# A change to a kernel

A Trainium2 kernel in raw Bass. Each change is traced through the code before it is run; then its result is given, and at the end why.

## The inputs

From the reference program:

~~~python
kernel_name = 'mk_flamingo_gated_d2_seqx_r4_4772d9'
~~~

The reference program's inputs, by name, type and shape:

~~~text
x: float32 [2, 1024, 256]
ctx_1024: float32 [2, 64, 256]
g_xattn: float32 [2]
g_ffn: float32 [2]
L0_xattn_Wq: float32 [256, 256]
L0_xattn_bq: float32 [256]
L0_xattn_Wk: float32 [256, 256]
L0_xattn_bk: float32 [256]
L0_xattn_Wv: float32 [256, 256]
L0_xattn_bv: float32 [256]
L0_ffn_gate_w: float32 [256, 16]
L0_ffn_w1: float32 [16, 256, 128]
L0_ffn_w3: float32 [16, 256, 128]
L0_ffn_w2: float32 [16, 128, 256]
L1_xattn_W: float32 [256, 512]
L1_xattn_b: float32 [256]
L1_ffn_w1_w: float32 [1024, 256]
L1_ffn_w1_s: float32 [1024]
L1_ffn_w2_w: float32 [1024, 256]
L1_ffn_w2_s: float32 [1024]
L1_ffn_h1_w: float32 [1024, 1024]
L1_ffn_h1_s: float32 [1024]
L1_ffn_h2_w: float32 [1024, 1024]
L1_ffn_h2_s: float32 [1024]
L1_ffn_w3_w: float32 [256, 1024]
L1_ffn_w3_s: float32 [256]
~~~

## The kernel

This version passes the check below. Parts that the changes do not touch are left out, as marked.

~~~python
from contextlib import ExitStack
import concourse.bass as bass
from concourse import mybir
F32 = mybir.dt.float32
F32R = mybir.dt.float32r
I32 = mybir.dt.int32
U32 = mybir.dt.uint32
F16 = mybir.dt.float16
ALU = mybir.AluOpType
ACT = mybir.ActivationFunctionType
AX = mybir.AxisListType
P = 128
D = 256
DK = D // P
T = 2048
NT = T // P
TG = 4
GN = TG * P
NG = NT // TG
NB = 2
KEYS = 64
E = 16
H = 128
TOPK = 2
F = 1024
FK = F // P
PANEL = 512
NPAN = FK + 2 * 2 * FK + DK * FK * P // PANEL
# ... lines 29 to 31 left out
LATE = 16
C_BQ, C_BK, C_S1, C_S2, C_H1, C_H2, C_N = 0, 2, 4, 12, 20, 28, 36
R_BV, R_B1, R_S3, R_G, R_N = 0, 256, 512, 768, 772
# ... lines 35 to 40 left out
class Chain:
    def __init__(self, eng, sem):
        self.eng, self.sem, self.n = eng, sem, 0
    def __call__(self, ins):
        self.n += 1
        ins.then_inc(self.sem, 1)
    def done(self):
        self.eng.wait_ge(self.sem, self.n)
    def restart(self):
        self.done()
        self.eng.sem_clear(self.sem)
        self.n = 0
def flamingo_kernel(nc, x, ctxT, cols, rows, wq, wkT, wvT, gate, experts, w1T, w2T, panels, consts, identity, out):
    with ExitStack() as ctx:
# ... lines 55 to 65 left out
        def sem(name):
            return ctx.enter_context(nc.semaphore(name))
        Wr, w_end = place("Wr", [P, NPAN * PANEL], F32R)
# ... lines 69 to 74 left out
        X, _ = place("X", [P, NT, D])
        xt_off = at[0]
        xTh, _ = place("xTh", [P, DK, GN], F32R)
# ... lines 78 to 81 left out
        xn, _ = place("xn", [P, TG, D])
        y2, _ = place("y2", [P, TG, D])
        stage, _ = place("stage", [P, 2, PANEL])
        wlo_off = at[0]
        Wlo, _ = place("Wlo", [P, 2, PANEL], F32R)
        W1h, _ = place("W1h", [P, DK, D], F32R)
        W1l, _ = place("W1l", [P, DK, D], F32R)
        ident, _ = place("ident", [P, P])
        colv, _ = place("colv", [P, C_N])
        tg, _ = place("tg", [P, 4])
        w3s, _ = place("w3s", [P, D])
        crow, _ = place("crow", [P, NB, D])
        stats, _ = place("stats", [P, TG, 6])
        LN = 4
# ... lines 96 to 101 left out
        ones, _ = place("ones", [1, P])
# ... lines 103 to 106 left out
        diff, _ = place("diff", [P, NPAN])
# ... lines 108 to 112 left out
            def put(name, shape, dt=F32):
                size = 2 if dt == F16 else 4
                for n in shape[1:]:
                    size *= n
                offset = top[0]
                top[0] += size + -size % 32
                assert top[0] <= end, (name, top[0], end)
                return nc.alloc_sbuf_tensor_at(name, shape, dt, offset=offset)
            return put
        e_off = w_end - 4 * LATE * PANEL
        put = over(e_off, b_end)
        EH, EL = put("EH", [P, E * EXP_COLS], F32R), put("EL", [P, E * EXP_COLS], F32R)
        put = over(w_off, e_off)
        r_off = w_off
        Wq, WkT, WvT, W2T = (put(n, [P, DK, D]) for n in ("Wq", "WkT", "WvT", "W2T"))
        route_end = w_off + 4 * 4 * DK * D
        rowv = put("rowv", [1, R_N])
# ... lines 130 to 132 left out
        xa = put("xa", [P, 2, TG, D])
        ctxTs = put("ctxTs", [P, DK, P])
# ... lines 135 to 138 left out
        V = put("V", [KEYS, NB, D])
        csum = put("csum", [P, DK * NB])
        xb = put("xb", [P, NG, TG, D])
        NES = 4
        ES = put("ES", [P, NES, EXP_COLS])
        put = over(xt_off, sg_off)
        xaT, xbT = put("xaT", [P, DK, GN]), put("xbT", [P, DK, GN])
        put = over(sg_off, xn_off)
        pr = put("pr", [P, 2, TG, KEYS])
        pT = put("pT", [KEYS, GN])
        mx, den, coef = (put(n, [P, TG]) for n in ("mx", "den", "coef"))
        put = over(xn_off, wlo_off)
        W1s = put("W1s", [P, DK, D])
        cmean = put("cmean", [P, DK * NB, P])
        ones128 = put("ones128", [P, P])
        put = over(r_off, route_end)
        lt = put("lt", [P, NT, E])
        eq = put("eq", [P, TOPK, E, NT])
        both = put("both", [P, E, NT])
# ... lines 158 to 160 left out
        put = over(row_off, xa_off)
        blk_eq = put("blk_eq", [1, NBLK, E])
        put = over(xa_off, xa_off + 8 * TG * D)
# ... lines 164 to 168 left out
        posf, prow, pblk = (put(n, [P, TOPK * NT]) for n in ("posf", "prow", "pblk"))
        cnti, prowi = put("cnti", [P, E], U32), put("prowi", [P, TOPK * NT], U32)
        ohb = put("ohb", [P, TOPK, NT, NBLK], F16)
        esum = put("esum", [1, NBLK])
# ... lines 173 to 178 stand in the diff
        bxh, bxl = put("bxh", [P, 2, DK, P], F32R), put("bxl", [P, 2, DK, P], F32R)
# ... lines 180 to 195 stand in the diff
        pe_setup, act_setup, dve_setup = sem("pe_setup"), sem("act_setup"), sem("dve_setup")
        dve_flag, act_pan, dve_pan = sem("dve_flag"), sem("act_pan"), sem("dve_pan")
        pool_late = sem("pool_late")
        ln_var, ln_rstd, ln_done = ([sem(f"{n}{i}") for i in range(LN)] for n in ("ln_var", "ln_rstd", "ln_done"))
        pe_xaT, act_xaT, pe_s, dve_s, act_p = (sem(n) for n in ("pe_xaT", "act_xaT", "pe_s", "dve_s", "act_p"))
        dve_den, pe_pT, act_pT, pe_o, dve_x1 = (sem(n) for n in ("dve_den", "pe_pT", "act_pT", "pe_o", "dve_x1"))
        pe_xbT, act_xbT, dve_res = sem("pe_xbT"), sem("act_xbT"), sem("dve_res")
        pe_lg, dve_lt, act_lt, dve_both, pe_rank = (sem(n) for n in ("pe_lg", "dve_lt", "act_lt", "dve_both", "pe_rank"))
        dve_oh, pe_perm, dve_perm = sem("dve_oh"), sem("pe_perm"), sem("dve_perm")
        b_tx, b_xh, b_xl, b_gu, b_si, b_h, b_th, b_hh, b_hl, b_y, b_ye = (sem(f"b_{n}") for n in (
            "tx", "xh", "xl", "gu", "si", "h", "th", "hh", "hl", "y", "ye"))
        f_pe, f_act, f_h, f_hh, f_hl = ([sem(f"{k}{s}") for s in range(FK)] for k in
                                        ("f_pe", "f_act", "f_h", "f_hh", "f_hl"))
        f_w3, f_w3r = [sem("f_w3a"), sem("f_w3b")], sem("f_w3r")
        f_out, f_dma = sem("f_out"), sem("f_dma")
        n_x2, n_T, n_h3, n_l3, n_row, n_p1, n_T4, n_h4, n_l4 = (sem(n) for n in (
            "n_x2", "n_T", "n_h3", "n_l3", "n_row", "n_p1", "n_T4", "n_h4", "n_l4"))
        lo_ready, lo_used = sem("lo_ready"), sem("lo_used")
# ... lines 214 to 219 left out
        def blocks(eng, turn, last, before=None):
# ... lines 221 to 229 left out
                    turn(4 * j + c, c)
            for i in range(first + 4 * count, last + 1):
# ... lines 232 to 237 stand in the diff
            return Wlo[:, w % 2, :]
        def hold(eng, i):
            if not isinstance(i, int):
                eng.sem_inc(held, 1)
        def tiles(g):
            return lambda j: X[:, bass.ds(g * TG + j, 1), :].rearrange("p a d -> p (a d)")
        def group(g):
            return X[:, bass.ds(g * TG, TG), :]
        @block.sync
        def _(eng):
# ... lines 248 to 251 left out
            eng.dma_start(X[:, 0:TG, :], x_tiles[:, 0:TG, :]).then_inc(dma_x, 16)
            for dst, src in ((ctxTs, ctxT), (WkT, wkT), (Wq, wq), (WvT, wvT), (gw, gate), (W2T, w2T), (W1s, w1T)):
                eng.dma_start(dst[:, :, :], src.rearrange("(k p) n -> p k n", p=P)).then_inc(dma_w, 16)
            for dst, src in ((colv, cols), (rowv, rows), (ident, identity), (kc, consts)):
                eng.dma_start(dst[:, :], src).then_inc(dma_w, 16)
            for g in range(1, NG):
                eng.wait_ge(dma_x, 16 * g)
                eng.dma_start(X[:, g * TG:(g + 1) * TG, :], x_tiles[:, g * TG:(g + 1) * TG, :]).then_inc(dma_x, 16)
            for e in range(NES):
                load_expert(e)
            for b in range(2):
                eng.dma_start(stage[:, b, :], panels[b]).then_inc(dma_pan[b], 16)
# ... lines 264 to 277 stand in the diff
            def ys_blocks(i):
                return ys_dram.rearrange("(b p) d -> b p d", p=P)[i]
# ... lines 280 to 286 stand in the diff
            eng.wait_ge(pool_flag, 1)
            general = eng.value_load(flag[0:1, 0:1], min_val=0, max_val=1)
            with eng.If(general == 1):
                eng.wait_ge(pool_late, LATE)
                with eng.Fori(0, NG) as g:
                    with eng.Fori(0, NPAN // 2) as j:
                        for b in range(2):
                            eng.wait_ge(lo_ready, g * NPAN + 2 * j + (b + 1))
                            eng.dma_start(stage[:, b, :], panels[2 * j + b]).then_inc(dma_pan[b], 16)
# ... lines 296 to 298 left out
        def _(eng):
# ... lines 300 to 306 left out
            own.done()
            eng.memset(flagf[:, :], 0.0).then_inc(pool_const, 1)
# ... lines 309 to 315 stand in the diff
                                  ALU.mult).then_inc(ln_rstd[which], 1)
            done = [0]
            def split_low(n):
                for e in range(done[0], min(E, done[0] + n)):
                    eng.wait_ge(act_eh, e + 1)
                    eng.tensor_tensor(EL[:, e * EXP_COLS:(e + 1) * EXP_COLS], ES[:, e % NES, :],
                                      EH[:, e * EXP_COLS:(e + 1) * EXP_COLS].bitcast(F32),
                                      ALU.subtract).then_inc(pool_el, 1)
# ... lines 324 to 332 left out
            eng.wait_ge(dve_perm, 1)
# ... lines 334 to 340 left out
            def gather_rows(g):
                if g > 0:
                    eng.wait_ge(n_T4, g)
                for j in range(TG):
                    for r, dst in enumerate((xn, y2)):
# ... lines 346 to 354 stand in the diff
            for b in range(4):
                eng.wait_ge(dma_ys[b], 16 * (NBLK // 4) + 16)
            gather_rows(0)
            eng.wait_ge(dve_flag, 1)
            own(eng.partition_all_reduce(flagf[:, 1:2], flagf[:, 0:1], P, bass.bass_isa.ReduceOp.max))
            own.done()
            eng.tensor_copy(flag[:, :], flagf[:, 1:2]).then_inc(pool_flag, 1)
            eng.wait_ge(pool_flag, 1)
# ... lines 363 to 386 stand in the diff
                add_row(g)
            with eng.If(general == 1):
                eng.wait_ge(act_pan, NPAN)
                eng.wait_ge(pool_late, LATE)
                eng.sem_inc(lo_ready, 2)
                eng.sem_inc(lo_used, 2)
                for g in range(NG):
                    low_panels(g, 0, 2 * FK)
                    if g < NG - 1:
                        front(g + 1)
                    low_panels(g, 2 * FK, 4 * FK)
# ... lines 398 to 409 stand in the diff
                own(eng.bn_aggr(mv[:, which, j, :], stats[:, j, :]))
            own.done()
            if not (isinstance(g, int) and g == 0):
                eng.wait_ge(ln_rstd[which], 2 * g)
            own(eng.tensor_scalar(nmean[:, which, :], mv[:, which, :, 0], -1.0, None, ALU.mult))
            own.done()
            eng.tensor_scalar(veps[:, which, :], mv[:, which, :, 1], EPS, None, ALU.add).then_inc(ln_var[which], 1)
        def normalise(eng, src, dst, which, g):
            eng.wait_ge(ln_rstd[which], 2 * g + 2)
            hold(eng, g)
# ... lines 420 to 428 stand in the diff
            eng.wait_ge(dma_x, 16)
            statistics(eng, own, tiles(0), 0, 0)
            eng.wait_ge(dma_w, 16 * SETUP_LOADS)
            own(eng.reduce_sum(csum[:, :], ctxTs[:, :, :].rearrange("p k (b n) -> p (k b) n", b=NB), AX.X))
            own(eng.memset(ones128[:, :], 1.0))
# ... lines 434 to 456 stand in the diff
                own(eng.reduce_max(mx[:, :], sc, AX.X))
                own.done()
                eng.tensor_tensor(pr[:, g % 2, :, :], sc, mx[:, :].unsqueeze(2).to_broadcast([P, TG, KEYS]),
                                  ALU.subtract).then_inc(dve_s, 1)
            def weights_sum(g):
                eng.wait_ge(act_p, g + 1)
                own(eng.reduce_sum(den[:, :], pr[:, g % 2, :, :], AX.X))
                own.done()
                own(eng.reciprocal(den[:, :], den[:, :]))
                own.done()
# ... lines 467 to 481 stand in the diff
                    weights_sum(k - 1)
# ... lines 483 to 493 stand in the diff
            c_r, c_b = kc[:, K_R:K_R + P], kc[:, K_B:K_B + NBLK]
            c_e, c_tok, c_seg = kc[:, K_E:K_E + E], kc[:, K_TOK:K_TOK + NT], kc[:, K_SEG:K_SEG + E * NT]
            eng.wait_ge(pe_lg, NG)
            own(eng.reduce_max(mxr[:, :], lg, AX.X))
            own.done()
            eng.tensor_tensor(lt[:, :, :], lg, mxr[:, :].unsqueeze(2).to_broadcast([P, NT, E]),
                              ALU.subtract).then_inc(dve_lt, 1)
# ... lines 501 to 519 left out
            eng.tensor_tensor(both[:, :, :], eq[:, 0, :, :], eq[:, 1, :, :], ALU.add).then_inc(dve_both, 1)
# ... lines 521 to 588 left out
            eng.tensor_copy(perm[:, :], bank[2][:, 0:NBLK]).then_inc(dve_perm, 1)
            def low_x(i, b):
                eng.wait_ge(b_xh, i + 1)
                eng.tensor_tensor(bxl[:, b, :, :], bank[b][:, 0:DK * P].rearrange("p (k n) -> p k n", k=DK),
                                  bxh[:, b, :, :].bitcast(F32), ALU.subtract).then_inc(b_xl, 1)
            def product(i, b):
                eng.wait_ge(b_si, i + 1)
                eng.tensor_tensor(bh[:, b, :], bank[2 + b][:, H:2 * H], bsg[:, b, :], ALU.mult).then_inc(b_h, 1)
            def low_h(i, b):
# ... lines 598 to 606 stand in the diff
                if not whole or i + 1 < NBLK:
                    low_x(i + 1, (c + 1) % 2)
                if not whole or 0 <= i < NBLK:
                    product(i, c % 2)
# ... lines 611 to 619 stand in the diff
            own.done()
# ... lines 621 to 651 stand in the diff
                ins.then_inc(n_l4, 1)
            def ffn(g, more):
                g3 = 3 * g
                for m in range(FK + 1):
                    if m < FK:
                        eng.wait_ge(f_act[m], g3 + 2)
                        eng.scalar_tensor_tensor(sg[:, m % 3, :], bank[2 * (m % 2) + 1][:, :], colv[:, C_S2 + m:C_S2 + m + 1],
                                                 sg[:, m % 3, :], ALU.mult, ALU.mult).then_inc(f_h[m], 1)
                    if m > 0:
                        eng.wait_ge(f_hh[m - 1], g + 1)
                        eng.tensor_tensor(hA[1][:, m - 1, :], sg[:, (m - 1) % 3, :], hA[0][:, m - 1, :].bitcast(F32),
                                          ALU.subtract).then_inc(f_hl[m - 1], 1)
                for layer, h in ((1, hB), (2, hA)):
                    for m in range(FK):
# ... lines 666 to 671 left out
                        eng.tensor_tensor(h[1][:, m, :], sg[:, r, :], h[0][:, m, :].bitcast(F32),
                                          ALU.subtract).then_inc(f_hl[m], 1)
# ... lines 674 to 681 left out
                for q in range(2):
# ... lines 683 to 694 stand in the diff
            x3(0)
# ... lines 696 to 700 left out
        @block.scalar
# ... lines 702 to 709 stand in the diff
                    eng.wait_ge(dma_exp[e % NES], 16 * (e // NES + 1))
                    eng.activation(EH[:, e * EXP_COLS:(e + 1) * EXP_COLS], ES[:, e % NES, :],
                                   ACT.Copy).then_inc(act_eh, 1)
                done[0] += n
            norm(tiles(0), lambda j: xa[:, 0, j, :], 0, 0)
            eng.wait_ge(pe_setup, 1)
# ... lines 716 to 723 stand in the diff
                    ins = eng.activation(dst[:, k, :], bank[b + k][:, :], ACT.Copy)
                    ins.then_inc(done_sem, 1)
            for k in range(NG + 2):
                if k < NG:
                    empty(xaT, 0, pe_xaT, k + 1, act_xaT)
# ... lines 729 to 734 stand in the diff
                    norm(tiles(k + 1), lambda j: xa[:, (k + 1) % 2, j, :], 0, k + 1)
# ... lines 736 to 746 stand in the diff
                eng.wait_ge(b_tx, i + 1)
                eng.activation(bxh[:, b, :, :].rearrange("p k n -> p (k n)"), bank[b][:, 0:DK * P],
                               ACT.Copy).then_inc(b_xh, 1)
# ... lines 750 to 752 left out
            def high_h(i, b):
                eng.wait_ge(b_th, i + 1)
                eng.activation(bhh[:, b, :], bank[4 + b][:, 0:P], ACT.Copy).then_inc(b_hh, 1)
            def rows_out(i, b, c4):
                eng.wait_ge(b_y, i + 1)
# ... lines 758 to 769 stand in the diff
                    high_x(i + 1, (c + 1) % 2)
                if not whole or 0 <= i < NBLK:
                    silu(i, c % 2)
                if not whole or 1 <= i <= NBLK:
# ... lines 774 to 779 left out
            def norm3(g):
                norm(tiles(g), lambda j: xn[:, j, :], 2, g)
            def norm4(g):
                norm(tiles(g), lambda j: xn[:, j, :], 3, g)
# ... lines 784 to 793 stand in the diff
                    if m < FK:
# ... lines 795 to 801 left out
                    if m > 0:
                        eng.wait_ge(f_h[m - 1], g + 1)
                        eng.activation(hA[0][:, m - 1, :], sg[:, (m - 1) % 3, :], ACT.Copy).then_inc(f_hh[m - 1], 1)
# ... lines 805 to 821 left out
                eng.wait_ge(f_out, g + 1)
                eng.dma_start(out_tiles[:, bass.ds(g * TG, TG), :], outb[:, :, :]).then_inc(f_dma, 16)
# ... lines 824 to 832 left out
        def _(eng):
            mm = eng.matmul
            def three(dst, lhs, rhs, first, last):
                mm(dst, lhs[0], rhs[1], start=first, stop=False)
                mm(dst, lhs[1], rhs[0], start=False, stop=False)
                return mm(dst, lhs[0], rhs[0], start=False, stop=last)
            eng.wait_ge(dma_w, 16 * SETUP_LOADS)
            eng.wait_ge(pool_const, 1)
            for d in range(DK):
                for k in range(DK):
# ... lines 843 to 861 stand in the diff
                    mm(bank[4][:, c * P:(c + 1) * P], Wq[:, k, c * P:(c + 1) * P], kT[:, k, :], start=k == 0, stop=k == DK - 1)
# ... lines 863 to 871 stand in the diff
                b = g // (NG // NB)
                eng.wait_ge(act_xaT, 2 * g + 2)
                eng.wait_ge(dve_s, g)
                mm(bank[2][:, 0:TG * KEYS], ones[:, :], qkrow[:, b, :, :].rearrange("p t n -> p (t n)"),
# ... lines 876 to 882 left out
            def attend(g):
                b = g // (NG // NB)
                eng.wait_ge(act_pT, g + 1)
# ... lines 886 to 894 stand in the diff
                    t = g * TG + j
                    for k in range(DK):
# ... lines 897 to 924 stand in the diff
            mm(bank[0][:, 0:E * NT], kc[:, K_TRI:K_TRI + P], rhs, start=True, stop=True)
            mm(bank[1][:, 0:E * NT], ones128[:, :], rhs, start=True, stop=True).then_inc(pe_rank, 1)
            eng.wait_ge(dve_oh, TOPK)
            for n in range(TOPK * NT):
                ins = mm(bank[2][:, 0:NBLK], ohr[:, n, :], ohb[:, n // NT, n % NT, :], start=n == 0, stop=n == TOPK * NT - 1)
# ... lines 930 to 935 left out
            def x_columns(i, b, c4):
                eng.wait_ge(dma_xg[c4 % 4], 16 * (i // 4) + 16 if isinstance(i, int) else 4 * (i - c4) + 16 * (c4 // 4) + 16)
# ... lines 938 to 962 left out
            def pe_block(i, c):
                whole = isinstance(i, int)
# ... lines 965 to 970 left out
                if not whole or 2 <= i <= NBLK + 1:
                    down(i - 2, c % 2, offsets[c % 4])
            offsets = []
            eng.wait_ge(dve_perm, 1)
# ... lines 975 to 984 stand in the diff
                    dst = bank[6 + j // 2][:, (j % 2) * D:(j % 2 + 1) * D]
# ... lines 986 to 995 stand in the diff
                def low_part(count):
                    w = panel[0]
                    panel[0] += 1
                    eng.wait_ge(lo_ready, g * NPAN + (w + 3))
                    return Wlo[:, w % 2, :]
                for m in range(FK):
# ... lines 1002 to 1010 left out
                    for u in range(2):
                        dst = bank[2 * (m % 2) + u][:, :]
# ... lines 1013 to 1021 left out
                for layer, h in ((1, hA), (2, hB)):
                    if layer == 2:
                        eng.wait_ge(pool_late, LATE)
                    for m in range(FK):
# ... lines 1026 to 1051 left out
                            T3(g + 1)
                        if more and layer == 2 and m == 1:
# ... lines 1054 to 1060 stand in the diff
                                      (2, [FK - 1]), (3, range(FK))):
                        for k in chunks:
                            if j == 0:
                                eng.wait_ge(f_hl[k], g3 + 3 + 1)
                            w = Wr[:, base + k * D:base + (k + 1) * D]
                            dst = bank[4 + j // 2][:, (j % 2) * D:(j % 2 + 1) * D]
# ... lines 1067 to 1070 left out
                else:
                    for k in range(FK):
# ... lines 1073 to 1076 left out
                        for j in range(TG):
                            dst = bank[4 + j // 2][:, (j % 2) * D:(j % 2 + 1) * D]
# ... lines 1079 to 1092 left out
            eng.wait_ge(act_pan, NPAN)
# ... lines 1094 to 1151 left out
~~~

## The check

Each version is built for the chip and then run in the instruction-level simulator with its race detector on. The run must end, and the outputs must be finite and agree with the reference within bounds. A version can fail by a data race, a semaphore race, a deadlock, NaN or inf, wrong values, a read of memory that it has not written, or a refusal by the build. The simulator fills memory that was never written with NaN and refuses most reads of bytes that still belong to an earlier tile.

## Change 1, to the kernel above

~~~diff
--- before.py
+++ after.py
@@ -173,6 +173,7 @@
         put = over(xt_off, sg_off)
         ohr = put("ohr", [P, TOPK * NT, P], F16)
         kc = nc.alloc_sbuf_tensor_at("kc", [P, K_N], F32, offset=wlo_off)
+        STAGES = 4
         xg = nc.alloc_sbuf_tensor_at("xg", [P, 4, D], F32, offset=xn_off)
         yb = nc.alloc_sbuf_tensor_at("yb", [P, 4, D], F32, offset=xn_off + 4 * TG * D)
         put = over(xt_off, sg_off)
@@ -180,16 +181,17 @@
         bhh, bhl = put("bhh", [P, 2, H], F32R), put("bhl", [P, 2, H], F32R)
         put = over(sg_off, xn_off)
         bsg, bh = put("bsg", [P, 2, H]), put("bh", [P, 2, H])
+        stage2 = put("stage2", [P, STAGES - 2, PANEL])
         outb = nc.alloc_sbuf_tensor_at("outb", [P, TG, D], F32, offset=bl_off)
         hA = [Ah[:, :].rearrange("p (k t) -> p k t", k=FK), Al[:, :].rearrange("p (k t) -> p k t", k=FK)]
         hB = [Bh[:, :].rearrange("p (k t) -> p k t", k=FK), Bl[:, :].rearrange("p (k t) -> p k t", k=FK)]
         bank = [psum(f"bank{i}") for i in range(8)]
         dma_x, dma_w, held = sem("dma_x"), sem("dma_w"), sem("held")
-        dma_pan = [sem("dma_pan0"), sem("dma_pan1")]
+        dma_pan = [sem(f"dma_pan{b}") for b in range(4)]
         dma_exp = [sem(f"dma_exp{b}") for b in range(NES)]
         dma_xb, dma_ys = sem("dma_xb"), [sem(f"dma_ys{b}") for b in range(4)]
         dma_xg = [sem(f"dma_xg{b}") for b in range(4)]
-        dma_yg = sem("dma_yg")
+        dma_yg = [sem(f"dma_yg{j}") for j in range(TG)]
         pool_own, dve_own, act_own = sem("pool_own"), sem("dve_own"), sem("act_own")
         pool_const, pool_flag = sem("pool_const"), sem("pool_flag")
         act_eh, pool_el = sem("act_eh"), sem("pool_el")
@@ -232,6 +234,9 @@
                 if before and i % 4 == 0:
                     before(i)
                 turn(i, i)
+        def panel_stage(c):
+            c %= STAGES
+            return stage[:, c, :] if c < 2 else stage2[:, c - 2, :]
         def panel_place(w):
             if w < NPAN - LATE:
                 return Wr[:, w * PANEL:(w + 1) * PANEL]
@@ -264,14 +269,18 @@
             for g in range(NG):
                 for e in range(NES + 3 * g, NES + 3 * g + 3):
                     load_expert(e)
-                eng.wait_ge(ln_done[1], g + 1)
+                eng.wait_ge(ln_done[1], TG * (g + 1))
                 eng.dma_start(xb_dram.rearrange("(t p) d -> p t d", p=P)[:, g * TG:(g + 1) * TG, :],
                               xb[:, g, :, :]).then_inc(dma_xb, 16)
             def sp_block(i, c):
                 whole = isinstance(i, int)
-                if not whole or 0 <= i < NPAN - 2:
+                if c == -1:
+                    eng.wait_ge(dve_perm, 1)
+                    for b in range(2, STAGES):
+                        eng.dma_start(panel_stage(b), panels[b]).then_inc(dma_pan[b], 16)
+                if not whole or 0 <= i < NPAN - STAGES:
                     eng.wait_ge(dve_pan, i + 1)
-                    eng.dma_start(stage[:, c % 2, :], panels[i + 2]).then_inc(dma_pan[c % 2], 16)
+                    eng.dma_start(panel_stage(c), panels[i + STAGES]).then_inc(dma_pan[c % STAGES], 16)
                 if not whole or i >= 2:
                     eng.wait_ge(b_ye, i - 1)
                     eng.dma_start(ys_blocks(i - 2), yb[:, (c - 2) % 4, :]).then_inc(dma_ys[(c - 2) % 4], 16)
@@ -280,7 +289,7 @@
             blocks(eng, sp_block, NBLK + 1)
             for w in range(LATE):
                 if w < 2:
-                    eng.wait_ge(dve_pan, NPAN - 1 + w)
+                    eng.wait_ge(dve_pan, NPAN - STAGES + 1 + w)
                 else:
                     eng.wait_ge(pool_late, w - 1)
                 eng.dma_start(stage[:, w % 2, :], panels[NPAN - LATE + w]).then_inc(dma_pan[w % 2], 16)
@@ -309,7 +318,7 @@
             def factors(which, g):
                 eng.wait_ge(ln_var[which], g + 1)
                 if not (isinstance(g, int) and g == 0):
-                    eng.wait_ge(ln_done[which], g)
+                    eng.wait_ge(ln_done[which], TG * g)
                 eng.tensor_tensor(rstd[:, which, :], veps[:, which, :], mhalf[:, :], ALU.pow).then_inc(ln_rstd[which], 1)
                 eng.wait_ge(ln_rstd[which], 2 * g + 1)
                 eng.tensor_tensor(nmr[:, which, :], nmean[:, which, :], rstd[:, which, :],
@@ -346,9 +355,9 @@
                         eng.indirect_dma_start(out=dst[:, j, :], out_offset=None, in_=ys_dram,
                                                in_offset=bass.IndirectOffsetOnAxis(
                                                    ap=slots[:, r, g * TG + j:g * TG + j + 1], axis=0)
-                                               ).then_inc(dma_yg, 16)
+                                               ).then_inc(dma_yg[j], 16)
             def add_row(g):
-                eng.wait_ge(ln_done[2], g + 1)
+                eng.wait_ge(ln_done[2], TG * (g + 1))
                 b = g // (NG // NB)
                 eng.tensor_tensor(group(g), group(g), crow[:, b:b + 1, :].to_broadcast([P, TG, D]),
                                   ALU.add).then_inc(n_row, 1)
@@ -363,24 +372,27 @@
             general = eng.value_load(flag[0:1, 0:1], min_val=0, max_val=1)
             def late_panels(first, last):
                 for w in range(first, last):
-                    eng.wait_ge(dma_pan[w % 2], 16 * (NPAN // 2 + w // 2 + 1))
+                    eng.wait_ge(dma_pan[w % 2], 16 * (NPAN // STAGES + w // 2 + 1))
                     eng.tensor_copy(Wr[:, (NPAN - LATE + w) * PANEL:(NPAN - LATE + w + 1) * PANEL],
                                     stage[:, w % 2, :]).then_inc(pool_late, 1)
-            late_panels(0, 4)
+            late_panels(0, 1)
             factors(2, 0)
-            late_panels(4, 6)
+            late_panels(1, 2)
             add_row(0)
-            late_panels(6, 8)
+            late_panels(2, 4)
             factors(3, 0)
-            late_panels(8, LATE)
+            late_panels(4, LATE)
             def low_panels(g, first, last):
                 with eng.Fori(first // 2, last // 2) as j:
                     for b in range(2):
-                        eng.wait_ge(dma_pan[b], (g * (NPAN // 2) + j) * 16 + ((NPAN + LATE) // 2 + 1) * 16)
+                        eng.wait_ge(dma_pan[b], (g * (NPAN // 2) + j) * 16 + (NPAN // STAGES + LATE // 2 + 1) * 16)
                         eng.wait_ge(lo_used, g * NPAN + 2 * j + (b + 1))
                         eng.tensor_tensor(Wlo[:, b, :], stage[:, b, :],
                                           Wr[:, bass.ds((2 * j + b) * PANEL, PANEL)].bitcast(F32),
                                           ALU.subtract).then_inc(lo_ready, 1)
+            def add_residual(g):
+                eng.wait_ge(f_w3r, 2 * g + 3)
+                eng.tensor_tensor(outb[:, :, :], outb[:, :, :], group(g), ALU.add).then_inc(f_out, 1)
             def front(g):
                 gather_rows(g)
                 factors(2, g)
@@ -398,12 +410,18 @@
                     if g < NG - 1:
                         factors(3, g + 1)
                     low_panels(g, 4 * FK, NPAN)
+                    add_residual(g)
             with eng.Else():
-                for g in range(1, NG):
-                    front(g)
-                    factors(3, g)
-        def statistics(eng, own, src, which, g):
+                for g in range(NG):
+                    if g < NG - 1:
+                        front(g + 1)
+                        factors(3, g + 1)
+                    add_residual(g)
+        def statistics(eng, own, src, which, g, make=None):
             for j in range(TG):
+                if make:
+                    make(j)
+                    own.done()
                 own(eng.bn_stats(stats[:, j, :], src(j)))
             own.done()
             for j in range(TG):
@@ -420,9 +438,7 @@
             for j in range(TG):
                 ins = eng.activation(dst(j), src(j), ACT.Identity, bias=nmr[:, which, j:j + 1],
                                      scale=rstd[:, which, j:j + 1])
-                if j < TG - 1:
-                    yield ins
-            ins.then_inc(ln_done[which], 1)
+                ins.then_inc(ln_done[which], 1)
         @block.vector
         def _(eng):
             own = Chain(eng, dve_own)
@@ -434,23 +450,25 @@
             own.done()
             eng.tensor_scalar(cmean[:, :, :], csum[:, :].unsqueeze(2).to_broadcast([P, DK * NB, P]), 1.0 / KEYS, None,
                               ALU.mult).then_inc(dve_setup, 1)
-            own(eng.tensor_copy(W1h[:, :, :], W1s[:, :, :]))
-            own.done()
-            own(eng.tensor_tensor(W1l[:, :, :], W1s[:, :, :], W1h[:, :, :].bitcast(F32), ALU.subtract))
-            own(eng.memset(diff[:, :], 0.0))
             eng.wait_ge(pe_setup, 2)
-            own(eng.tensor_copy(V[:, :, :], bank[1][0:KEYS, :].rearrange("p (b d) -> p b d", b=NB)))
-            eng.wait_ge(pe_setup, 4)
             own(eng.tensor_copy(QK[:, :, :], bank[4][:, 0:DK * P].rearrange("p (k n) -> p k n", k=DK)))
             for b in range(NB):
                 own(eng.tensor_copy(qkrow[:, b, :, :], bank[5][0:1, b * KEYS:(b + 1) * KEYS].unsqueeze(1)
                                     .to_broadcast([1, TG, KEYS])))
-            eng.wait_ge(act_setup, 3)
-            own(eng.tensor_scalar(w3s[:, :], bank[2][:, 0:D], tg[:, 3:4], None, ALU.mult))
-            own(eng.tensor_scalar(crow[:, :, :], bank[3][:, :].rearrange("p (b d) -> p b d", b=NB), tg[:, 1:2], None,
-                                  ALU.mult))
             own.done()
             eng.memset(eoff[:, :], 0).then_inc(dve_setup, 1)
+            def rest_of_setup():
+                eng.wait_ge(pe_setup, 4)
+                own(eng.tensor_copy(V[:, :, :], bank[7][0:KEYS, :].rearrange("p (b d) -> p b d", b=NB)))
+                eng.wait_ge(act_setup, 3)
+                own(eng.tensor_scalar(w3s[:, :], bank[6][:, 0:D], tg[:, 3:4], None, ALU.mult))
+                own(eng.tensor_scalar(crow[:, :, :], bank[3][:, :].rearrange("p (b d) -> p b d", b=NB), tg[:, 1:2],
+                                      None, ALU.mult))
+                own.done()
+                eng.memset(diff[:, :], 0.0).then_inc(dve_setup, 1)
+                own(eng.tensor_copy(W1h[:, :, :], W1s[:, :, :]))
+                own.done()
+                own(eng.tensor_tensor(W1l[:, :, :], W1s[:, :, :], W1h[:, :, :].bitcast(F32), ALU.subtract))
             def scores_shifted(g):
                 eng.wait_ge(pe_s, g + 1)
                 sc = bank[2][:, 0:TG * KEYS].rearrange("p (t n) -> p t n", t=TG)
@@ -467,15 +485,13 @@
                 own(eng.tensor_scalar(coef[:, :], den[:, :], tg[:, 0:1], None, ALU.mult))
                 own.done()
             def attended(g):
-                eng.wait_ge(pe_o, g + 1)
-                for j in range(TG):
+                def make(j):
+                    eng.wait_ge(pe_o, TG * g + j + 1)
                     own(eng.scalar_tensor_tensor(tiles(g)(j), bank[4 + j // 2][:, (j % 2) * D:(j % 2 + 1) * D],
                                                  coef[:, j:j + 1], tiles(g)(j), ALU.mult, ALU.add))
-                own.done()
-                own(eng.memset(mx[:, 0:1], 0.0))
-                own.done()
+                statistics(eng, own, tiles(g), 1, g, make)
             def residual(g):
-                eng.wait_ge(ln_done[1], g + 1)
+                eng.wait_ge(ln_done[1], TG * (g + 1))
                 own(eng.scalar_tensor_tensor(group(g), xb[:, g, :, :], tg[:, 2:3], group(g), ALU.mult, ALU.add))
             for k in range(NG + 2):
                 if 1 <= k <= NG:
@@ -483,11 +499,12 @@
                 if k + 1 < NG:
                     eng.wait_ge(dma_x, 16 * (k + 2))
                     statistics(eng, own, tiles(k + 1), 0, k + 1)
+                if 1 <= k <= NG:
+                    attended(k - 1)
                 if k < NG:
                     scores_shifted(k)
-                if 1 <= k <= NG:
-                    attended(k - 1)
-                    statistics(eng, own, tiles(k - 1), 1, k - 1)
+                if k == 0:
+                    rest_of_setup()
                 if k >= 2:
                     residual(k - 2)
             lg = bank[6][:, 0:NT * E].rearrange("p (t e) -> p t e", t=NT)
@@ -598,9 +615,9 @@
                 eng.wait_ge(b_hh, i + 1)
                 eng.tensor_tensor(bhl[:, b, :], bank[4 + b][:, 0:P], bhh[:, b, :].bitcast(F32),
                                   ALU.subtract).then_inc(b_hl, 1)
-            def check_panel(w, b, rounded):
+            def check_panel(w, c, rounded):
                 eng.wait_ge(act_pan, w + 1)
-                eng.scalar_tensor_tensor(stage[:, b, :], stage[:, b, :], 1.0, rounded.bitcast(F32), ALU.mult,
+                eng.scalar_tensor_tensor(panel_stage(c), panel_stage(c), 1.0, rounded.bitcast(F32), ALU.mult,
                                          ALU.not_equal, accum_out=diff[:, bass.ds(w, 1)]).then_inc(dve_pan, 1)
             def dve_block(i, c):
                 whole = isinstance(i, int)
@@ -611,9 +628,9 @@
                 if not whole or 1 <= i <= NBLK:
                     low_h(i - 1, (c - 1) % 2)
                 if not whole:
-                    check_panel(i, c % 2, Wr[:, bass.ds(i * PANEL, PANEL)])
+                    check_panel(i, c, Wr[:, bass.ds(i * PANEL, PANEL)])
                 elif i in range(NPAN):
-                    check_panel(i, c % 2, panel_place(i))
+                    check_panel(i, c, panel_place(i))
             eng.wait_ge(dve_perm, 1)
             blocks(eng, dve_block, NBLK + 1)
             own(eng.reduce_max(flagf[:, 0:1], diff[:, :], AX.X))
@@ -621,31 +638,32 @@
             eng.tensor_scalar(flagf[:, 0:1], flagf[:, 0:1], 1.0, None, ALU.min).then_inc(dve_flag, 1)
             own.restart()
             def x2(g):
-                eng.wait_ge(dma_yg, 16 * 2 * TG * g + 16 * 2 * TG)
-                for r, src in enumerate((xn, y2)):
-                    for j in range(TG):
+                def make(j):
+                    eng.wait_ge(dma_yg[j], 16 * TOPK * g + 16 * TOPK)
+                    for r, src in enumerate((xn, y2)):
+                        if r:
+                            own.done()
                         w = wtop[:, bass.ds(g * TG + j, 1), r:r + 1].rearrange("p a b -> p (a b)")
                         own(eng.scalar_tensor_tensor(tiles(g)(j), src[:, j, :], w, tiles(g)(j), ALU.mult, ALU.add))
-                    own.done()
-                statistics(eng, own, tiles(g), 2, g)
+                statistics(eng, own, tiles(g), 2, g, make)
             def low3(g):
-                eng.wait_ge(n_h3, g + 1)
                 for k in range(DK):
+                    eng.wait_ge(n_h3, DK * g + k + 1)
                     ins = eng.tensor_tensor(xTl[:, k, :], bank[6 + k][:, :], xTh[:, k, :].bitcast(F32), ALU.subtract)
                     if k < DK - 1:
                         own(ins)
                 ins.then_inc(n_l3, 1)
             def x3(g):
-                eng.wait_ge(n_row, g + 1)
-                eng.wait_ge(n_p1, g + 1)
-                for q in range(2):
-                    rows_ = X[:, bass.ds(g * TG + 2 * q, 2), :].rearrange("p a d -> p (a d)")
-                    own(eng.scalar_tensor_tensor(rows_, bank[6 + q][:, :], tg[:, 1:2], rows_, ALU.mult, ALU.add))
-                own.done()
-                statistics(eng, own, tiles(g), 3, g)
+                def make(j):
+                    if j % 2 == 0:
+                        eng.wait_ge(n_row, g + 1)
+                        eng.wait_ge(n_p1, 2 * g + j // 2 + 1)
+                        rows_ = X[:, bass.ds(g * TG + j, 2), :].rearrange("p a d -> p (a d)")
+                        own(eng.scalar_tensor_tensor(rows_, bank[6 + j // 2][:, :], tg[:, 1:2], rows_, ALU.mult, ALU.add))
+                statistics(eng, own, tiles(g), 3, g, make)
             def low4(g):
-                eng.wait_ge(n_h4, g + 1)
                 for k in range(DK):
+                    eng.wait_ge(n_h4, DK * g + k + 1)
                     ins = eng.tensor_tensor(xTl[:, k, :], bank[6 + k][:, :], xTh[:, k, :].bitcast(F32), ALU.subtract)
                     if k < DK - 1:
                         own(ins)
@@ -683,12 +701,7 @@
                     eng.wait_ge(f_w3[q], g + 1)
                     ins = eng.tensor_tensor(outb[:, 2 * q:2 * q + 2, :], bank[4 + q][:, :].rearrange("p (t d) -> p t d", t=2),
                                             w3s[:, :].unsqueeze(1).to_broadcast([P, 2, D]), ALU.mult)
-                    if q == 0:
-                        own(ins)
-                ins.then_inc(f_w3r, 1)
-                eng.wait_ge(f_w3r, g + 2)
-                own.done()
-                eng.tensor_tensor(outb[:, :, :], outb[:, :, :], group(g), ALU.add).then_inc(f_out, 1)
+                    ins.then_inc(f_w3r, 1)
                 own.restart()
             x2(0)
             low3(0)
@@ -702,8 +715,7 @@
         def _(eng):
             own = Chain(eng, act_own)
             def norm(src, dst, which, g):
-                for ins in normalise(eng, src, dst, which, g):
-                    own(ins)
+                normalise(eng, src, dst, which, g)
             done = [0]
             def split_high(n):
                 for e in range(done[0], min(E, done[0] + n)):
@@ -716,8 +728,6 @@
             for d in range(DK):
                 eng.activation(kT[:, d, :], bank[0][:, d * P:(d + 1) * P], ACT.Identity,
                                bias=colv[:, C_BK + d:C_BK + d + 1]).then_inc(act_setup, 1)
-            eng.wait_ge(pe_setup, 2)
-            eng.activation(tg[:, :], bank[2][:, D:D + 4], ACT.Tanh).then_inc(act_setup, 1)
             def empty(dst, b, ready, n, done_sem):
                 eng.wait_ge(ready, n)
                 for k in range(DK):
@@ -729,6 +739,8 @@
                 if 1 <= k <= NG:
                     eng.wait_ge(pe_pT, k)
                     eng.activation(pT[:, :], bank[3][0:KEYS, :], ACT.Copy).then_inc(act_pT, 1)
+                if k >= 2:
+                    norm(tiles(k - 2), lambda j: xb[:, k - 2, j, :], 1, k - 2)
                 if k + 1 < NG:
                     if k >= 1:
                         eng.wait_ge(pe_xaT, k)
@@ -736,11 +748,12 @@
                 if k < NG:
                     eng.wait_ge(dve_s, k + 1)
                     eng.activation(pr[:, k % 2, :, :], pr[:, k % 2, :, :], ACT.Exp).then_inc(act_p, 1)
+                if k == 0:
+                    eng.wait_ge(pe_setup, 4)
+                    eng.activation(tg[:, :], bank[6][:, D:D + 4], ACT.Tanh).then_inc(act_setup, 1)
                 if k >= 2:
                     empty(xbT, 0, pe_xbT, k - 1, act_xbT)
                 split_high(3)
-                if 1 <= k <= NG:
-                    norm(tiles(k - 1), lambda j: xb[:, k - 1, j, :], 1, k - 1)
             eng.wait_ge(dve_lt, 1)
             eng.activation(lt[:, :, :], lt[:, :, :], ACT.Exp).then_inc(act_lt, 1)
             def high_x(i, b):
@@ -758,12 +771,13 @@
                 eng.wait_ge(dma_ys[c4 % 4], 16 * (i // 4) + 16 if isinstance(i, int) else 4 * (i - c4) + 16 * (c4 // 4) + 16)
                 eng.activation(yb[:, c4 % 4, :], bank[6 + b][:, 0:D], ACT.Copy).then_inc(b_ye, 1)
             def round_panel(w, c):
-                eng.wait_ge(dma_pan[c % 2], 16 * (w // 2) + 16 if isinstance(w, int) else 8 * (w - c) + 16 * (c // 2) + 16)
+                eng.wait_ge(dma_pan[c % STAGES], 16 * (w // STAGES) + 16 if isinstance(w, int)
+                            else 4 * (w - c) + 16 * (c // STAGES) + 16)
                 dst = panel_place(w) if isinstance(w, int) else Wr[:, bass.ds(w * PANEL, PANEL)]
                 if isinstance(w, int) and w >= NPAN - LATE + 2:
                     eng.wait_ge(dve_pan, w - 1)
                 hold(eng, w)
-                eng.activation(dst, stage[:, c % 2, :], ACT.Copy).then_inc(act_pan, 1)
+                eng.activation(dst, panel_stage(c), ACT.Copy).then_inc(act_pan, 1)
             def act_block(i, c):
                 whole = isinstance(i, int)
                 if not whole or i + 1 < NBLK:
@@ -784,10 +798,7 @@
             def high(g, ready, done_sem):
                 eng.wait_ge(ready, g + 1)
                 for k in range(DK):
-                    ins = eng.activation(xTh[:, k, :], bank[6 + k][:, :], ACT.Copy)
-                    if k < DK - 1:
-                        own(ins)
-                ins.then_inc(done_sem, 1)
+                    eng.activation(xTh[:, k, :], bank[6 + k][:, :], ACT.Copy).then_inc(done_sem, 1)
             def ffn(g, more):
                 g3 = 3 * g
                 for m in range(FK + 1):
@@ -843,19 +854,6 @@
                     ins = mm(bank[0][:, d * P:(d + 1) * P], WkT[:, k, d * P:(d + 1) * P], ctxTs[:, k, :],
                              start=k == 0, stop=k == DK - 1)
             ins.then_inc(pe_setup, 1)
-            for b in range(NB):
-                dst = bank[1][0:KEYS, b * D:(b + 1) * D]
-                mm(dst, ones[:, 0:KEYS], rowv[:, R_BV:R_BV + D], start=True, stop=False)
-                for k in range(DK):
-                    mm(dst, ctxTs[:, k, b * KEYS:(b + 1) * KEYS], WvT[:, k, :], start=False, stop=k == DK - 1)
-            mm(bank[2][:, 0:D + 4], ones[:, :], rowv[:, R_S3:R_G + 4], start=True, stop=True).then_inc(pe_setup, 1)
-            eng.wait_ge(dve_setup, 1)
-            for b in range(NB):
-                dst = bank[3][:, b * D:(b + 1) * D]
-                mm(dst, ones[:, :], rowv[:, R_B1:R_B1 + D], start=True, stop=False)
-                for k in range(DK):
-                    ins = mm(dst, cmean[:, k * NB + b, :], W2T[:, k, :], start=False, stop=k == DK - 1)
-            ins.then_inc(pe_setup, 1)
             eng.wait_ge(act_setup, 2)
             for c in range(DK):
                 for k in range(DK):
@@ -863,9 +861,23 @@
             for k in range(DK):
                 ins = mm(bank[5][0:1, 0:P], colv[:, C_BQ + k:C_BQ + k + 1], kT[:, k, :], start=k == 0, stop=k == DK - 1)
             ins.then_inc(pe_setup, 1)
-            def transposes(src, b, sem_done):
-                for k in range(DK):
-                    for j in range(TG):
+            def rest_of_setup():
+                for b in range(NB):
+                    dst = bank[7][0:KEYS, b * D:(b + 1) * D]
+                    mm(dst, ones[:, 0:KEYS], rowv[:, R_BV:R_BV + D], start=True, stop=False)
+                    for k in range(DK):
+                        mm(dst, ctxTs[:, k, b * KEYS:(b + 1) * KEYS], WvT[:, k, :], start=False, stop=k == DK - 1)
+                mm(bank[6][:, 0:D + 4], ones[:, :], rowv[:, R_S3:R_G + 4], start=True, stop=True).then_inc(pe_setup, 1)
+                for b in range(NB):
+                    dst = bank[3][:, b * D:(b + 1) * D]
+                    mm(dst, ones[:, :], rowv[:, R_B1:R_B1 + D], start=True, stop=False)
+                    for k in range(DK):
+                        ins = mm(dst, cmean[:, k * NB + b, :], W2T[:, k, :], start=False, stop=k == DK - 1)
+                ins.then_inc(pe_setup, 1)
+            def transposes(src, b, which, g, sem_done):
+                for j in range(TG):
+                    eng.wait_ge(ln_done[which], TG * g + j + 1)
+                    for k in range(DK):
                         ins = eng.transpose(bank[b + k][:, j * P:(j + 1) * P], src[:, j, k * P:(k + 1) * P], ident[:, :])
                 ins.then_inc(sem_done, 1)
             def scores(g):
@@ -886,9 +898,8 @@
                 if g > 0:
                     eng.wait_ge(ln_var[1], g)
                 for j in range(TG):
-                    ins = mm(bank[4 + j // 2][:, (j % 2) * D:(j % 2 + 1) * D], pT[:, j * P:(j + 1) * P], V[:, b, :],
-                             start=True, stop=True)
-                ins.then_inc(pe_o, 1)
+                    mm(bank[4 + j // 2][:, (j % 2) * D:(j % 2 + 1) * D], pT[:, j * P:(j + 1) * P], V[:, b, :],
+                       start=True, stop=True).then_inc(pe_o, 1)
             def logits(g):
                 eng.wait_ge(act_xbT, 2 * g + 2)
                 for j in range(TG):
@@ -897,28 +908,30 @@
                         ins = mm(bank[6][:, t * E:(t + 1) * E], xbT[:, k, j * P:(j + 1) * P], gw[:, k, :],
                                  start=k == 0, stop=k == DK - 1)
                 ins.then_inc(pe_lg, 1)
-            eng.wait_ge(dve_setup, 2)
             for k in range(NG + 2):
                 if k < NG:
-                    eng.wait_ge(ln_done[0], k + 1)
                     if k >= 3:
                         eng.wait_ge(act_xbT, 2 * (k - 2))
-                    transposes(xa[:, k % 2, :, :], 0, pe_xaT)
+                    transposes(xa[:, k % 2, :, :], 0, 0, k, pe_xaT)
+                if k == 0:
+                    eng.wait_ge(dve_setup, 2)
+                if k == 1:
+                    eng.wait_ge(dve_setup, 3)
                 if 1 <= k <= NG:
                     eng.wait_ge(act_p, k)
                     for j in range(TG):
                         ins = eng.transpose(bank[3][0:KEYS, j * P:(j + 1) * P], pr[:, (k - 1) % 2, j, :], ident[:, :])
                     ins.then_inc(pe_pT, 1)
+                if 1 <= k <= NG:
+                    attend(k - 1)
                 if k < NG:
                     scores(k)
+                if k == 0:
+                    rest_of_setup()
                 if k >= 2:
-                    eng.wait_ge(ln_done[1], k - 1)
-                    if k == NG + 1:
+                    if k >= NG:
                         eng.wait_ge(act_xbT, 2 * (k - 2))
-                    transposes(xb[:, k - 2, :, :], 0, pe_xbT)
-                if 1 <= k <= NG:
-                    attend(k - 1)
-                if k >= 2:
+                    transposes(xb[:, k - 2, :, :], 0, 1, k - 2, pe_xbT)
                     logits(k - 2)
             eng.wait_ge(dve_both, 1)
             rhs = both[:, :, :].rearrange("p e t -> p (e t)")
@@ -975,10 +988,9 @@
             eng.wait_ge(pool_el, E)
             blocks(eng, pe_block, NBLK + 1, load_offsets)
             def T3(g):
-                eng.wait_ge(ln_done[2], g + 1)
                 if not (isinstance(g, int) and g == 0):
                     eng.wait_ge(n_l4, g)
-                transposes(xn, 6, n_T)
+                transposes(xn, 6, 2, g, n_T)
             def part1(g):
                 eng.wait_ge(n_l3, g + 1)
                 for j in range(TG):
@@ -986,10 +998,10 @@
                     for k in range(DK):
                         ins = three(dst, (xTh[:, k, j * P:(j + 1) * P], xTl[:, k, j * P:(j + 1) * P]),
                                     (W1h[:, k, :], W1l[:, k, :]), k == 0, k == DK - 1)
-                ins.then_inc(n_p1, 1)
+                    if j % 2:
+                        ins.then_inc(n_p1, 1)
             def T4(g):
-                eng.wait_ge(ln_done[3], g + 1)
-                transposes(xn, 6, n_T4)
+                transposes(xn, 6, 3, g, n_T4)
             def ffn(g, more, general):
                 g3 = 3 * g
                 panel = [0]
@@ -1054,7 +1066,7 @@
                             part1(g + 1)
                         if more and layer == 2 and m == 6:
                             T4(g + 1)
-                eng.wait_ge(f_w3r, g + 1)
+                eng.wait_ge(f_w3r, 2 * g + 1)
                 base = 5 * FK * PANEL
                 if not general:
                     for j, chunks in ((0, range(FK - 1)), (2, range(FK - 1)), (0, [FK - 1]), (1, range(FK)),
~~~

### Trace

1. The hunks, in order.
- `STAGES = 4`; new `stage2` [P, 2, PANEL] placed after `bsg`, `bh` in `over(sg_off, xn_off)`.
- `dma_pan` grows to four semaphores; `dma_yg` becomes one per tile j.
- `panel_stage(c)` maps c % 4 to `stage` or `stage2`.
- Sync: `ln_done[1]` counts tiles; preload of slots 2 and 3; refill of `panels[i + 4]`; late-panel wait on `dve_pan`.
- Pool: `ln_done` waits times TG; new `dma_pan` counts; `add_residual` moves from VectorE.
- `statistics` gains `make`; `normalise` increments per tile.
- VectorE setup split; `V` from bank 7, `w3s` from bank 6; `attended` fused with statistics and placed before `scores_shifted`.
- `x2` waits per tile, `low3` and `low4` per `k`, `x3` per pair of tiles; `f_w3r` gains 2 per group.
- ScalarE: Tanh moves into turn 0; the norm of `xb` moves to turn k for group k − 2, after the `pT` copy; `high` increments per k.
- TensorE: setup split, `transposes` waits per tile, `pe_o` per tile, `n_p1` twice per group, loop reordered.

2. Panel counts. NPAN = 8 + 32 + 16 = 56, so each slot gets 14 loads. `round_panel(5)` waits `dma_pan[1]` ≥ 32, the second load of slot 1. In the dynamic form i − c is a multiple of 4, so `4 * (w - c)` equals 16 · (w − c)/4. The refill of slot i % 4 waits `dve_pan` ≥ i + 1, which is `check_panel(i)`. Late panel 0 overwrites `stage[:, 0]`, last used by panel 52, and waits 53. Late panel 1 waits 54, for panel 53. Pool waits 16 · (14 + w//2 + 1), and `low_panels` starts at 16 · (14 + 8 + 1). All agree with the loads.

3. `stage2` is 2 · 512 · 4 = 4096 bytes, after 2048 bytes of `bsg` and `bh`. `sg` is indexed `sg[:, m % 3, :]` against whole banks, so three slots of 2048 bytes give 6144, an exact fit. The lines placing `sg` are left out. The earlier tenants `pr`, `pT`, `mx`, `den`, `coef` finish before VectorE's `dve_perm`, which the `c == -1` preload waits for. The start value of `blocks` is left out, but `high_x(i + 1, ...)` needs i = −1.

4. `setup` semaphores. `pe_setup`: 1 for kT, 2 for banks 4 and 5, 3 and 4 in `rest_of_setup`. VectorE reads banks 4, 5 at 2 and banks 7, 6, 3 at 4. `cmean` is read by TensorE after `dve_setup` ≥ 2, whose increment follows the `cmean` write and an `own.done()`. `tg` is written at `act_setup` 3; VectorE waits for 3 in turn 0, before `weights_sum(0)` in turn 1. TensorE's `dve_setup` ≥ 3 in turn 1 precedes the transposes into bank 3 and `logits` into bank 6. No cycle arises: TensorE posts `pe_setup` 4 in its turn 0, where it waits only for counts that ScalarE and VectorE post before they wait for `pe_setup` 4.

5. Bank 0 at start. TensorE's first `transposes(xa, 0, ...)` now precedes the `dve_setup` wait. ScalarE's kT reads of bank 0 are covered by `eng.wait_ge(act_setup, 2)`, earlier on TensorE.

6. `attend` against the fused `attended`. TensorE writes `bank[4 + j // 2][:, (j % 2) * D:(j % 2 + 1) * D]` and now increments `pe_o` after every j. For g = 0: j = 0 writes bank 4 columns 0–255 (`pe_o` = 1), j = 1 writes bank 4 columns 256–511 (`pe_o` = 2), j = 2 and 3 write bank 5. Each output spans all 128 partitions, since `pT[:, j * P:(j + 1) * P]` has 128 columns. VectorE's `make(0)` runs `eng.wait_ge(pe_o, TG * g + j + 1)`, that is ≥ 1, and reads bank 4 columns 0–255. Is the matmul for j = 1 ordered against that read? It has no wait between it and j = 0, and VectorE waits for 2 only after the read. The Trainium skill, "PSUM — Partial Sum Buffer", states that a TensorE write and a VectorE read on one bank and quadrant collide even on disjoint columns, and that guards go by bank, not by address. The old code waited for one increment after all four matmuls. The same holds for j = 2 (wait ≥ 3, read bank 5) against the matmul for j = 3, and for every g up to 3. The read and the write share a bank with nothing ordering them, first in turn k = 1.

7. Banks 0 and 1 between the `xa` and `xb` transposes. TensorE turn 2 writes `xa` group 2, later `xb` group 0. `scores(2)` waits `act_xaT` ≥ 6 in between, so the banks are emptied. Turn 3's `xa` transposes wait `act_xbT` ≥ 2. Turn 4 has no `scores`, and `k >= NG` supplies `act_xbT` ≥ 4; turn 5 waits 6. `logits(k - 2)` waits `act_xbT` ≥ 2g + 2 before the next turn in any case. The readers wait for the single increment after all eight transposes.

8. Deadlock in the reordered loop, turn 2. TensorE's `xb` transposes need `ln_done[1]` 1 to 4, from ScalarE's turn 2 norm. That norm follows `pe_pT` ≥ 2, posted earlier in TensorE's turn 2, and needs `ln_rstd[1]` from Pool after VectorE's `attended(0)` in turn 1. VectorE's `residual(0)` needs the same count at the end of its turn 2. Pool's ordering of `factors` (lines 324 to 332) is left out. The printed waits form no cycle.

9. `x3` and `part1`. `n_p1` rises after j = 1 (bank 6 complete) and j = 3 (bank 7 complete). `make(0)` waits 2g + 1 and reads all of bank 6 while TensorE writes bank 7; `make(2)` waits 2g + 2. Here the guard is by whole bank, which holds.

10. `low3`, `low4`. VectorE reads bank 6 + k after `n_h3` ≥ 2g + k + 1, while ScalarE has moved to the other bank. No bank is shared. `x2` waits `dma_yg[j]` ≥ 32(g + 1), both gathers of tile j; the next group's gathers wait `n_T4`.

11. `f_w3r`. The old waits g + 1 on TensorE and g + 2 on VectorE imply one initial increment, in lines left out. With two per group the value after group g is 2g + 3, Pool's wait; TensorE's 2g + 1 is the value after group g − 1. `add_residual` touches `outb` and `X` in SBUF only, legal for GPSIMD. The lines guarding VectorE's next write of `outb` (666 to 671) are left out.

12. Weighing. The counts in steps 2, 4, 9, 10 and 11 are consistent, and no cycle is found. Step 6 leaves VectorE's read of bank 4 unordered against TensorE's matmul for j = 1 into the other half of that bank, on every schedule and early in the run. The remaining doubts, the space for `stage2` and left-out waits, rest on unprinted lines. The version should fail as a PSUM bank conflict, reported as a data race in `attended(0)`.

Verdict before the run: it fails with a data race (chance of passing: 12 in 100).

### Result

The version failed with a data race.

~~~text
PsumBankConflict: PSUM bank conflict (core 0): DVE READ(bank4) and the earlier PE WRITE(bank4) both use PSUM bank 4, partitions 0-31, and nothing orders them: the earlier instruction is PE instruction #54 and engine DVE is only synchronized with PE instructions through #53.
Prior Instruction I-3451 :  PE Matmult out=[dt.float32@bank4_set+256:[[512, 128], [1, 256]]] in=[dt.float32@V_97_set:[[512, 64], [1, 256]], dt.float32@pT_104_set+128:[[512, 64], [1, 128]]] start_tensor_calc=True stop_tensor_calc=True tile_size=(64, 128) tile_position=(0, 0)  update:S[pe_o]++1
Current Instruction I-1606 : DVE TensorScalarPtr wait:S[pe_o]>=1 out=[dt.float32@X_54_set:[[4096, 128], [1, 256]]] in=[dt.float32@bank4_set:[[512, 128], [1, 256]], dt.float32@coef_107_set:[[4, 128], [1, 1]], dt.float32@X_54_set:[[4096, 128], [1, 256]]] op0=AluOpType.mult reverse0=False op1=AluOpType.add reverse1=False apply_transpose=False is_tensor_scalar_addr=False is_scalar_tensor_tensor=True is_tensor_tensor_scan=False negate_second_output=False  update:S[dve_own]++1
~~~

## Trying a fix

Step 6 found this fault. The DVE instruction with `wait:S[pe_o]>=1` reads bank4, synchronized with PE only through #53, while PE #54, the matmul at `bank4_set+256`, is that step's j = 1. The wait must cover both matmuls of the bank; the printed `n_p1` and `n_h3` waits already do this by whole bank.

~~~diff
--- before.py
+++ after.py
@@ -487,5 +487,5 @@
             def attended(g):
                 def make(j):
-                    eng.wait_ge(pe_o, TG * g + j + 1)
+                    eng.wait_ge(pe_o, TG * g + 2 * (j // 2) + 2)
                     own(eng.scalar_tensor_tensor(tiles(g)(j), bank[4 + j // 2][:, (j % 2) * D:(j % 2 + 1) * D],
                                                  coef[:, j:j + 1], tiles(g)(j), ALU.mult, ALU.add))
~~~

The waits become 4g + 2 for j = 0 and 1, and 4g + 4 for j = 2 and 3, so each read follows both matmuls into its bank, while bank 4 can still be read as bank 5 is written. TensorE posts all four increments without waiting for these reads, so no cycle is added. The remaining risk is a later fault that this one hid, in `stage2`, the panel counts or the move of the final add to Pool, where some guarding lines are left out. Chance of passing: 77 in 100.

The patched version passed the check.

The run confirms that the wait in `attended` was the fault and shows no second one behind it; the patched version was not run on a chip. The patch cures the fault with the order that bank sharing needs. It gives up only the read of tile 0 or 2 beside the matmul of tile 1 or 3. `attend` could be mended instead, posting `pe_o` after odd tiles, as `part1` does with `n_p1`, with the wait recounted.

## Why change 1 failed

The deciding rule is from the Trainium skill, "PSUM — Partial Sum Buffer": PSUM is guarded by bank and quadrant, not by address. Before the change, one `ins.then_inc(pe_o, 1)` after all four matmuls, waited for as g + 1, protected both banks. A chip would be harmed when the accesses overlap: that page reports a collision error and mostly wrong read data (not run).

The trace in hindsight. Step 6 decided it. Its j = 2 and j = 3 pair on bank 5 is not in the message; the patched version covers it with the wait for 4g + 4.

Step 2 miscounts. `DK * FK * P // PANEL` is 2 · 8 · 128 // 512 = 4, so NPAN is 8 + 32 + 4 = 44, not 56. Each slot gets 11 loads, not 14. Late panels 0 and 1 follow panels 40 and 41 and wait for 41 and 42, and 11 replaces 14 in Pool's counts. The code computes these from NPAN, and 44 is also a multiple of 4, so the step's conclusion that the counts agree still holds.

Steps 3, 8 and 11 rested on left-out lines: the size of `sg`, the start of `blocks`, Pool's order of `factors`, the initial `f_w3r` increment and the `outb` guard. The build accepted `stage2`. The patched version leaves those lines unchanged and passes, which settles them for the simulator only.

To carry over. When a single completion increment after several matmuls is split into one per tile, check which tiles share a PSUM bank and a 32-partition quadrant. The reader's wait must cover every matmul that can still be writing that bank in a quadrant that the reader touches, not only the one that wrote its columns.
